# A change to a kernel

A Trainium2 kernel in raw Bass. Each change is traced through the code before it is run; then its result is given, and at the end why.

## The inputs

From the reference program:

~~~python
kernel_name = 'mk_seq_postln_d1_jaxref_r2_ef2616'
_drawn_inputs = setup_inputs
def setup_inputs(seed: int=0):
    np.random.seed(seed)
    _w = jnp.asarray
    def _L0_attn_setup():
        import jax, jax.numpy as jnp
        import numpy as np
        B, N, D = (4, 2048, 512)
        H, M = (16, 128)
        DH = D // H
        def _feature_map(t, omega):
            t_omega = jnp.einsum('bhnd,dm->bhnm', t, omega)
            norm_sq = 0.5 * jnp.sum(t * t, axis=-1, keepdims=True)
            return jnp.exp(t_omega - norm_sq)
        key = jax.random.key(seed)
        ks = jax.random.split(key, 6)
        x = jax.random.normal(ks[0], (B, N, D), dtype=jnp.float32)
        Wqkv = jax.random.normal(ks[1], (D, 3 * D), dtype=jnp.float32) * 0.02
        bqkv = jnp.zeros((3 * D,), dtype=jnp.float32)
        Wout = jax.random.normal(ks[2], (D, D), dtype=jnp.float32) * 0.02
        bout = jnp.zeros((D,), dtype=jnp.float32)
        omega = jax.random.normal(ks[3], (DH, M), dtype=jnp.float32)
        return {'x': x, 'Wqkv': Wqkv, 'bqkv': bqkv, 'Wout': Wout, 'bout': bout, 'omega': omega}
    _L0_attn_in = _L0_attn_setup()
    def _L0_ffn_setup():
        import jax, jax.numpy as jnp
        import numpy as np
        R = 64
        key = jax.random.key(seed)
        k1, k2, k3 = jax.random.split(key, 3)
        B, S, D_IN, D_OUT = (8, 2048, 512, 512)
        x = jax.random.normal(k1, (B, S, D_IN), dtype=jnp.float32)
        weight = jax.random.normal(k2, (D_OUT, D_IN), dtype=jnp.float32) * (1.0 / np.sqrt(D_IN))
        disha = jax.random.normal(k3, (R, D_OUT), dtype=jnp.float32) * 0.01
        return {'x': x, 'weight': weight, 'disha': disha}
    _L0_ffn_in = _L0_ffn_setup()
    _d = {'L0_attn_x': _L0_attn_in['x'], 'L0_attn_Wqkv': _L0_attn_in['Wqkv'], 'L0_attn_bqkv': _L0_attn_in['bqkv'], 'L0_attn_Wout': _L0_attn_in['Wout'], 'L0_attn_bout': _L0_attn_in['bout'], 'L0_attn_omega': _L0_attn_in['omega'], 'L0_ffn_weight': _L0_ffn_in['weight'], 'L0_ffn_disha': _L0_ffn_in['disha']}
    _x0 = _d['L0_attn_x']
    _d['L0_attn_x'] = jax.random.normal(jax.random.fold_in(jax.random.key(seed), 1), (8, 2048, 512), dtype=_x0.dtype)
    del _x0
    return _d
def setup_inputs(seed=0):
    import zlib
    import numpy as np
    out = dict(_drawn_inputs(seed))
    spreads = {'L0_attn_bqkv': (0.0, 0.1), 'L0_attn_bout': (0.0, 0.1)}
    factors = {}
    for name, (base, spread) in spreads.items():
        noise = np.random.default_rng([zlib.crc32(name.encode()), seed]).standard_normal(out[name].shape)
        drawn = base * np.exp(spread * noise) if base else spread * noise
        out[name] = jnp.asarray(drawn.astype(out[name].dtype))
    for name, factor in factors.items():
        out[name] = (out[name] * factor).astype(out[name].dtype)
    return out
~~~

## The kernel

This version passes the check below. Parts that the changes do not touch are left out, as marked.

~~~python
from contextlib import ExitStack
import concourse.bass as bass
from concourse import mybir
F32 = mybir.dt.float32
F16 = mybir.dt.float16
BF16 = mybir.dt.bfloat16
ALU = mybir.AluOpType
ACT = mybir.ActivationFunctionType
B, N, D = 8, 2048, 512
H, M = 16, 128
DH = D // H
P = 128
CHUNK = 512
CPB = N // CHUNK
TPC = CHUNK // P
KB = D // P
G = D // P
HPG = H // G
HALF = CHUNK // 2
W1 = DH + 1
WS = 16.0
NORM_MIN = -60000.0
STACK = 98
NORM_STEP = P // H
MOVES = 16 * (3 * HPG + 2)
LN_EPS = 1e-5
DEN_EPS = 1e-6
ORDER = """
KP0. KF7' KP0 QN' KF8' KV6' Z0' FF1'. KV7' FF1' AT2' KF9' KV8' KP1. NM6' KP1 KF10' NM7' WO2'. KV9'
WO2' AT3' QF0 KF11' KP2. Y2' KV10' Z1' KP2 QP0. KF12' KV11' QF1 QP0 WO3'. KV12' QF2 KF13' WO3' YT2'
KP3. KF14' QF3 KP3 KV13' QF4 KF15' QP1. KV14' Y3' QF5 KN QF6 QP1 FF2'. QF7 KV15' FF2' KFIN' VP0.
YT3' Z2' VP0 NM0 FF3'. FF3' NM1 VP1. AT0 NM2 VP1 QF8 Z3' KF0 NM3 QP2. QP2 KF1 WO0. KV0 QF9 WO0 KF2
VP2. AT1 KV1 QF10 Y0 VP2 KF3 QF11 WO1. QF12 YT0 KV2 QF13 WO1 QF14 QP3. KF4 QF15 XS QP3 KV3 Y1 VP3.
VP3 KV4 FF0. KF5 NM4 FF0 YT1 KV5 KF6 NM5
"""
ORDER_FIRST = """
KP0. KF4' KP0 KV3' KF5' KP1. KFIN' KV4' KF6' KP1 KV5' KF7' KP2. KV6' KF8' KP2 KV7' KF9' KP3. KV8' KF10'
# ... lines 38 to 40 left out
ORDER_K = """
KP0. KF4' KP0 KV3' KF5' KP1. KV4' KF6' KP1 KV5' KF7' KP2. KV6' KF8' KV7' KF9' KP2 KV8' KF10' KP3. KV9' KF11'
KV10' KF12' KP3 KV11' KF13' KV12' KF14' VP0. KV13' KF15' KV14' KN VP0 KV15' VP1. VP1 VP2. VP2 XS KF0
VP3. KF1 KV0 VP3 KF2 KV1 KF3 KV2
"""
ORDER_LAST = """
QN' FF1'. AT2' KF7' NM6' FF1' KV6' KF8' KV7' KF9' Z0' WO2'. KV8' NM7' KF10' KV9' WO2' AT3' KF11' Z1'
QP0. KV10' KF12' QP0 KV11' KV12' Y2' QF0 KF13' KF14' WO3'. YT2' KV13' WO3' QP1. KF15' KV14' QF1 QP1
QF2 Y3' FF2'. YT3' KV15' QF3 KFIN' FF2' QF4 QP2. QF5 QP2 QF6 QF7 Z2' QP3. NM0 QP3 NM1 FF3'. AT0 FF3'
NM2 QF8 NM3 WO0. Z3' QF9 WO0 AT1 QF10 QF11 WO1. Y0 QF12 WO1 QF13 YT0 QF14 QF15 FF0. Y1 FF0 NM4 YT1
NM5
"""
def pieces(text):
    out = []
    for word in text.split():
        kind = word.rstrip(".'0123456789")
        index = int(word[len(kind):].rstrip(".'") or 0)
        halved = kind in ("KP", "VP", "QP", "WO", "FF")
        out.append((kind, index, "first" if word.endswith(".") else "last" if halved else "all",
                    int("'" in word)))
    return out
def later(order, kinds):
    keyed = [(n + kinds.get(p[0], 0) + (0.5 if p[0] in kinds else 0), p) for n, p in enumerate(order)]
    return [p for _, p in sorted(keyed, key=lambda x: x[0])]
PE_ORDERS = [pieces(text) for text in (ORDER_FIRST, ORDER, ORDER_LAST, ORDER_K)]
ENDED = [[p for p in order if p[2] != "first"] for order in PE_ORDERS]
DVE_LAGS = {"AT": 1, "FF": 1, "KF": 1, "KP": 1, "QF": 1, "QN": 2, "QP": 1, "VP": 1, "WO": 2, "YT": 2, "Z": 1}
DVE_ORDERS = [later(order, DVE_LAGS) for order in ENDED]
SP_ORDERS = 4 * [pieces("""
XT NRQ' ST0' ST1' STK LX1 LX0 NRK ST2' ST3' LX3 LX2 STQ
""")]
A_KINDS = ("KP", "VP", "KN", "KF", "KV", "KFIN", "XS", "XT", "STK", "NRK")
Q_KINDS = ("QP", "QN", "STQ", "NRQ")
def build(nc, xt, x, wqkv, bqk, bv, wout, bout, omega, wffn, disha, out):
    ctx = ExitStack()
    with ctx:
        def sb(name, shape, dt):
            return ctx.enter_context(nc.sbuf_tensor(name, shape, dt))
        def ps(name):
            return ctx.enter_context(nc.psum_tensor(name, [P, 512], F32))
        def sem(name):
            return ctx.enter_context(nc.semaphore(name))
        wqkv_hi, wqkv_lo = (sb(f"wqkv_{s}", [P, KB, 3 * D], F16) for s in ("hi", "lo"))
        wout_hi, wout_lo = (sb(f"wout_{s}", [P, KB, D], F16) for s in ("hi", "lo"))
        wffn_hi, wffn_lo = (sb(f"wffn_{s}", [P, KB, D], F16) for s in ("hi", "lo"))
        xt_f = sb("xt_f", [P, KB, CHUNK], F32)
        xt_hi, xt_lo = (sb(f"xt_{s}", [P, CPB, KB, CHUNK], F16) for s in ("hi", "lo"))
# ... lines 88 to 91 left out
        squares = {s: sb(f"squares_{s}", [P, G, CHUNK], F32) for s in "kq"}
# ... lines 93 to 101 left out
        attn = sb("attn", [P, D], F32)
        at_hi, at_lo = (sb(f"at_{s}", [P, KB, P], F16) for s in ("hi", "lo"))
        yt_hi, yt_lo = (sb(f"yt_{s}", [P, 2, KB, P], F16) for s in ("hi", "lo"))
        rows = sb("rows", [P, TPC, D], F32)
        stats = sb("stats", [P, 2, 6], F32)
        mean_var = sb("mean_var", [P, 2, 2, 2], F32)
        rstd = sb("rstd", [P, 2, 2], F32)
        minus_half = sb("minus_half", [P, 1], F32)
        bias_qk = sb("bias_qk", [P, 2 * G], F32)
        bias_qk16 = sb("bias_qk16", [P, 2 * G], F32)
# ... lines 112 to 114 left out
        omega_s = sb("omega_s", [P, M], F16)
        norm_w = sb("norm_w", [P, 32], F32)
        ident = sb("ident", [P, P], F32)
        w_stage = q_feat[:, :, :].rearrange("p h n -> p (h n)").rearrange("p (s n) -> p s n", s=2)
        w_place = [w_stage[:, 0, 0:3 * D], w_stage[:, 1, 0:3 * D]] + \
            [squares[s][:, :, :].rearrange("p g n -> p (g n)")[:, 0:3 * D] for s in "kq"] + \
            [w_stage[:, 0, :], w_stage[:, 1, :]]
        kv_f = squares["k"][:, :, :].rearrange("p g n -> p (g n)")[:, 0:H * W1].rearrange(
# ... lines 123 to 125 left out
        kv_ps = [ps("kv_ps0"), ps("kv_ps1")]
        bank_a, bank_kf = ps("bank_a"), ps("bank_kf")
        bank_qf, bank_nm = ps("bank_qf"), ps("bank_nm")
        bank_x, bank_y = ps("bank_x"), ps("bank_y")
        def bank_of(b, c, kind, i):
            if kind in ("KP", "VP", "KN"):
                if isinstance(b, int) and b == 0:
                    return bank_x if kind == "KN" and shared(b, c) else bank_a if kind == "KN" else bank_y if i % 2 else bank_a
                return bank_a
            return bank_y if kind in ("WO", "FF") else bank_x
        def heads(bank):
            return bank[:, 0:8 * W1].rearrange("p (h w) -> p h w", w=W1)
        SETUP_JOBS = KB + 2
        names = """const_loaded w_hi w_ready pool_const dve_const setup kp_done vp_done kn_done kf_done kv_done
            k_hi k_sq k_lo v_hi_done v_lo_done kn_hi kn_lo k_exp kfl kfin fin_a fin_b fin_c k_stacked
            qp_done qn_done qf_done nm_done at_done wo_done yt_done ff_done q_hi q_sq q_lo qn_hi qn_lo
            q_exp qfl q_stacked den_done rec_done normed at_hi_done at_lo_done yt_hi_done yt_lo_done
            xb_done r1_done st1 ag1 var1 rstd1 y_done r2_done st2 ag2 var2 rstd2 z_done
            xt_loaded xt_hi_done xt_lo_done dve_waited sp_waited""".split()
        S = {n: sem(n) for n in names}
        w_loaded = [sem(f"w_loaded{n}") for n in range(SETUP_JOBS)]
        x_loaded = [sem(f"x_loaded{t}") for t in range(TPC)]
        stored = [sem(f"stored{t}") for t in range(TPC)]
        def wait(eng, name, value):
            if not isinstance(value, int) or value > 0:
                eng.wait_ge(S[name] if isinstance(name, str) else name, value)
        def chunk_of(b, c, kind, back=0):
            first = 0 if kind in A_KINDS else CPB - 1 if kind in Q_KINDS else CPB
            return CPB * b + c - back - first
        def runs(b, c, kind, back=0):
            return not isinstance(b, int) or 0 <= chunk_of(b, c, kind, back) < B * CPB
        def order_at(b, c):
            if not isinstance(b, int):
                return 1
            return 3 if b < 0 or b == 0 and c < CPB - 1 else 0 if b == 0 else 2 if b >= B else 1
        def shared(b, c):
            return order_at(b, c) == 3
        def slots(eng, orders, step):
            def slot(b, c):
                for kind, i, what, back in orders[order_at(b, c)]:
                    if runs(b, c, kind, back) and (kind != "KFIN" or (c - back) % CPB == CPB - 1):
                        step(b, c - back, kind, i, what)
            def iteration(b):
                for c in range(CPB):
                    slot(b, c)
            for b in range(B + 1):
                iteration(b)
            slot(B, CPB)
        block = ctx.enter_context(nc.Block())
        @block.sync
        def _(sp):
            def load_xt(k):
                sp.dma_start(xt_f[:, :, :], xt[k, :, :, :]).then_inc(S["xt_loaded"], 16)
# ... lines 179 to 193 left out
            def carry():
                sp.sem_inc(S["sp_waited"], 1)
            def load_x(b, c, t, n):
                tile = TPC * n + t
                wait(sp, stored[t], 16 * n)
                carry()
                sp.dma_start(rows[:, t, :], x[tile if isinstance(b, int) else sp.snap(tile), :, :]
                             ).then_inc(x_loaded[t], 16)
            def store(b, c, t, n):
                tile = TPC * n + t
                wait(sp, "z_done", tile + 1)
                carry()
                sp.dma_start(out[tile if isinstance(b, int) else sp.snap(tile), :, :], rows[:, t, :]
                             ).then_inc(stored[t], 16)
            def stack_up(s, n, name):
                def rows_of(row, t):
                    for j in range(HPG):
                        sp.dma_start(stack[s][DH * row:DH * (row + 1), :, j, :],
                                     t[DH * j:DH * (j + 1), :, :]).then_inc(S[name], 16)
# ... lines 213 to 219 left out
            def stack_norms(s, n, name):
                wait(sp, f"{s}n_lo", n + 1)
                for r in range(2):
                    sp.dma_start(stack[s][96 + r:97 + r, :, :, :].rearrange("p g j n -> p (g j) n"),
                                 half_norm[0:P:NORM_STEP, r, :]).then_inc(S[name], 16)
            def step(b, c, kind, i, what):
                kA, j, jq = 4 * b + c, 4 * b - 4 + c, 4 * b - 3 + c
                if kind == "XT":
                    n = (kA + 1) % (B * CPB)
                    n = n if isinstance(b, int) else sp.snap(n)
                    wait(sp, "xt_lo_done", kA + 1)
                    carry()
                    load_xt(n)
                elif kind == "STK":
                    stack_up("k", kA, "k_stacked")
                elif kind == "NRK":
                    stack_norms("k", kA, "k_stacked")
                elif kind == "STQ":
                    stack_up("q", jq, "q_stacked")
                elif kind == "NRQ":
                    stack_norms("q", jq, "q_stacked")
                elif kind == "LX":
                    load_x(b, c, i, j)
                elif kind == "ST":
                    store(b, c, i, j)
            slots(sp, SP_ORDERS, step)
            for t in range(TPC):
                sp.wait_ge(stored[t], 16 * B * CPB)
            sp.wait_ge(S["xt_loaded"], 16 * (B * CPB + 1))
        @block.tensor
        def _(pe):
            pe.wait_ge(S["setup"], 1)
            pe.wait_ge(S["pool_const"], 2)
            FREED = {"KP": ("k_lo", 4), "VP": ("v_lo_done", 4), "KN": ("kn_lo", 1), "QP": ("q_lo", 4),
                     "QN": ("qn_lo", 1), "AT": ("at_lo_done", 4), "YT": ("yt_lo_done", 4),
                     "WO": ("r1_done", 4), "FF": ("r2_done", 4)}
            def bank_free(b, c, kind, i):
                bank = bank_of(b, c, kind, i)
                order = ENDED[order_at(b, c)]
                at = next(n for n, p in enumerate(order) if p[:2] == (kind, i))
                there, order = c + order[at][3], order[:at]
                while not isinstance(b, int) and there > -CPB or isinstance(b, int) and CPB * b + there >= 0:
                    for k, n, _, back in reversed(order):
                        where = b + there // CPB if isinstance(b, int) else b
                        if k in FREED and bank_of(where, there % CPB, k, n) is bank and runs(b, there, k, back):
                            name, per = FREED[k]
                            wait(pe, name, per * chunk_of(b, there, k, back) + n + 1)
                            return
                    there -= 1
                    order = ENDED[order_at(b + there // CPB if isinstance(b, int) else b, there % CPB)]
            def twelve(bank, parts, what, done):
                at = [(kb, s, m) for kb in range(KB) for s, m in (("hi", "hi"), ("lo", "hi"), ("hi", "lo"))]
                for n in (range(0, 6) if what == "first" else range(6, 12)):
                    lhs, rhs = parts(*at[n])
                    last = nc.tensor.matmul(bank[:, :], lhs, rhs, start=n == 0, stop=n == 11)
                if what == "last":
                    last.then_inc(S[done], 1)
            w3, xt_p = {"hi": wqkv_hi, "lo": wqkv_lo}, {"hi": xt_hi, "lo": xt_lo}
            at_p, wo_p = {"hi": at_hi, "lo": at_lo}, {"hi": wout_hi, "lo": wout_lo}
            yt_p, wf_p = [{"hi": yt_hi[:, u, :, :], "lo": yt_lo[:, u, :, :]} for u in range(2)], {"hi": wffn_hi, "lo": wffn_lo}
            def norms(bank, done):
                for g in range(G):
                    last = nc.tensor.matmul(bank[32 * g:32 * (g + 1), :],
                                            norm_w[:, :], squares[done[0]][:, g, :], start=True, stop=True,
                                            skip_group_check=True)
                last.then_inc(S[done], 1)
            def step(b, c, kind, i, what):
# ... lines 287 to 303 left out
                elif kind == "KF":
                    t, g = i // G, i % G
                    if i == 0:
                        wait(pe, "k_stacked", MOVES * (kA + 1))
                    wait(pe, "k_exp", 16 * kA + i)
                    for jj in range(HPG):
                        last = nc.tensor.matmul(bank_kf[:, M * jj:M * (jj + 1)],
                                                stack["k"][0:STACK, g, jj, P * t:P * (t + 1)],
                                                omega_s[0:STACK, :], start=True, stop=True)
                    last.then_inc(S["kf_done"], 1)
                elif kind == "KV":
                    t, g = i // G, i % G
                    if g == 0:
                        wait(pe, "v_lo_done", TPC * kA + t + 1)
                    if i == 0 and c == 0:
                        wait(pe, "kfin", b)
                    wait(pe, "kfl", 16 * kA + i + 1)
                    for jj in range(HPG):
                        h = HPG * g + jj
# ... lines 323 to 342 left out
                elif kind == "QN":
                    wait(pe, "q_sq", G * (jq + 1))
                    bank_free(b, c, kind, i)
                    norms(bank_of(b, c, kind, i), "qn_done")
                elif kind == "QF":
                    half, pair = i // 8, i % 8
                    if i == 0:
                        wait(pe, "q_stacked", MOVES * (j + 1))
                    wait(pe, "q_exp", 16 * j + i)
                    for e in range(2):
                        hh = 2 * pair + e
                        last = nc.tensor.matmul(bank_qf[:, HALF * e:HALF * (e + 1)], omega_s[0:STACK, :],
                                                stack["q"][0:STACK, hh % G, hh // G,
                                                           HALF * half:HALF * (half + 1)],
                                                start=True, stop=True)
                    last.then_inc(S["qf_done"], 1)
                elif kind == "NM":
                    t, u = i // 2, i % 2
                    wait(pe, "qfl", 16 * j + 8 * (t // 2 + 1))
                    if i == 0:
                        wait(pe, "kfin", b)
                    wait(pe, "normed", 8 * j + i)
                    for hl in range(8):
                        h = 8 * u + hl
                        hh = G * (h % HPG) + h // HPG
                        pos = slice(P * (t % 2), P * (t % 2 + 1))
                        o = bank_nm[:, W1 * hl:W1 * (hl + 1)]
                        nc.tensor.matmul(o, q_feat_hi[:, hh, pos], kv_hi[:, h, :], start=True, stop=False)
                        nc.tensor.matmul(o, q_feat_hi[:, hh, pos], kv_lo[:, h, :], start=False, stop=False)
                        last = nc.tensor.matmul(o, q_feat_lo[:, hh, pos], kv_hi[:, h, :], start=False,
                                                stop=True)
                    last.then_inc(S["nm_done"], 1)
                elif kind in ("AT", "YT"):
                    if kind == "AT":
                        wait(pe, "normed", 8 * j + 2 * i + 2)
                    else:
                        wait(pe, "y_done", TPC * j + i + 1)
                    bank_free(b, c, kind, i)
                    src = attn[:, :] if kind == "AT" else rows[:, i, :]
                    for kb in range(KB):
                        last = nc.tensor.transpose(bank_x[:, P * kb:P * (kb + 1)],
                                                   src[:, P * kb:P * (kb + 1)], ident[:, :])
                    last.then_inc(S["at_done" if kind == "AT" else "yt_done"], 1)
                elif kind in ("WO", "FF"):
                    if what == "first":
                        wait(pe, "at_lo_done" if kind == "WO" else "yt_lo_done", TPC * j + i + 1)
                        bank_free(b, c, kind, i)
                    l, r = (at_p, wo_p) if kind == "WO" else (yt_p[i % 2], wf_p)
# ... lines 391 to 394 left out
        def _(act):
# ... lines 396 to 403 left out
            def square(s, bank, i, first_bias):
                m = first_bias + i
                nc.scalar.activation(squares[s][:, i, :], bank[:, :], ACT.Square,
                                     bias=bias_qk[:, m:m + 1], scale=1.0 / WS).then_inc(S[f"{s}_sq"], 1)
            def step(b, c, kind, i, what):
                kA, j, jq = 4 * b + c, 4 * b - 4 + c, 4 * b - 3 + c
                if kind == "KP":
                    project("k", bank_of(b, c, kind, i), kA, i, G)
                    if i == 0:
                        wait(act, "kn_done", kA)
                        if c == 1:
                            wait(act, "kfin", b)
                    square("k", bank_of(b, c, kind, i), i, G)
                elif kind == "QP":
                    project("q", bank_x, jq, i, 0)
                    if i == 0:
                        wait(act, "qn_done", jq)
                    square("q", bank_x, i, 0)
                elif kind == "VP":
                    wait(act, "vp_done", TPC * kA + i + 1)
                    if i == 0:
                        wait(act, "kv_done", 16 * kA)
                    nc.scalar.activation(v_hi[:, i, :, 0:DH],
                                         bank_of(b, c, kind, i)[:, :].rearrange("p (h d) -> p h d", d=DH),
                                         ACT.Copy).then_inc(S["v_hi_done"], 1)
                elif kind == "KF":
                    wait(act, "kf_done", 16 * kA + i + 1)
                    wait(act, "kv_done", 16 * kA + i - 1)
                    nc.scalar.activation(k_feat[:, i % 2, :], bank_kf[:, :], ACT.Exp,
                                         scale=1.0 / WS).then_inc(S["k_exp"], 1)
                elif kind == "QF":
                    wait(act, "qf_done", 16 * j + i + 1)
                    if isinstance(b, int) and j == 0 and i == 0:
                        wait(act, "w_ready", SETUP_JOBS)
                    if i % 8 == 0:
                        wait(act, "nm_done", 8 * j + i // 2)
                    pair = i % 8
                    nc.scalar.activation(q_feat[:, 2 * pair:2 * pair + 2, :],
                                         bank_qf[:, :].rearrange("p (e n) -> p e n", e=2), ACT.Exp,
                                         scale=1.0 / WS).then_inc(S["q_exp"], 1)
                elif kind == "AT":
                    wait(act, "at_done", TPC * j + i + 1)
                    wait(act, "wo_done", TPC * j + i)
                    nc.scalar.activation(at_hi[:, :, :], bank_x[:, :].rearrange("p (k n) -> p k n", k=KB),
                                         ACT.Copy).then_inc(S["at_hi_done"], 1)
                elif kind == "YT":
                    wait(act, "yt_done", TPC * j + i + 1)
                    wait(act, "ff_done", TPC * j + i - 1)
                    nc.scalar.activation(yt_hi[:, i % 2, :, :], bank_x[:, :].rearrange("p (k n) -> p k n", k=KB),
                                         ACT.Copy).then_inc(S["yt_hi_done"], 1)
            slots(act, ENDED, step)
        @block.vector
        def _(dve):
# ... lines 457 to 464 left out
            def split_x(slot, k):
                wait(dve, "xt_loaded", 16 * (k + 1))
                v.tensor_copy(xt_hi[:, slot, :, :], xt_f[:, :, :]).then_inc(S["xt_hi_done"], 1)
            def split_w(n, hi, lo):
                v.tensor_scalar(hi, w_place[n], WS, None, ALU.mult).then_inc(S["w_hi"], 1)
                dve.wait_ge(S["w_hi"], n + 1)
                v.scalar_tensor_tensor(out=lo, in0=w_place[n], scalar=WS, in1=hi, op0=ALU.mult,
                                       op1=ALU.subtract).then_inc(S["w_ready"], 1)
# ... lines 473 to 478 left out
            v.tensor_copy(omega_s[0:96, :], omega_f[0:96, :]).then_inc(S["dve_const"], 1)
            v.tensor_scalar(bias_qk16[:, :], bias_qk[:, :], WS, None, ALU.mult).then_inc(S["dve_const"], 1)
            v.tensor_scalar(bias_v16[:, :], bias_v16[:, :], WS, None, ALU.mult).then_inc(S["dve_const"], 1)
            dve.wait_ge(S["dve_const"], 11)
            v.tensor_tensor(omega_s[64:96, :], omega_f[64:96, :], omega_s[64:96, :],
                            ALU.subtract).then_inc(S["dve_const"], 1)
            dve.wait_ge(S["dve_const"], 12)
            dve.wait_ge(S["w_ready"], KB)
            v.memset(den[:, :, :], 1.0).then_inc(S["setup"], 1)
            for n, hi, lo in ((KB, wout_hi, wout_lo), (KB + 1, wffn_hi, wffn_lo)):
                dve.wait_ge(w_loaded[n], 16)
                if n == KB + 1:
                    for kb in range(KB):
                        at = w_place[n][:, D * kb:D * (kb + 1)]
                        v.tensor_tensor(at, at, attn[:, :], ALU.add).then_inc(S["dve_const"], 1)
                    dve.wait_ge(S["dve_const"], 12 + KB)
                split_w(n, *(w[:, :, :].rearrange("p k n -> p (k n)") for w in (hi, lo)))
            def stats_of(src, ln, u, before, value, s_name, a_name, v_name, n):
                dve.wait_ge(before, value)
                v.bn_stats(stats[:, ln, :], src).then_inc(S[s_name], 1)
                dve.wait_ge(S[s_name], n)
                dve.sem_inc(S["dve_waited"], 1)
                v.bn_aggr(mean_var[:, ln, u, :], stats[:, ln, :]).then_inc(S[a_name], 1)
                dve.wait_ge(S[a_name], n)
                v.tensor_scalar(mean_var[:, ln, u, 1:2], mean_var[:, ln, u, 1:2], LN_EPS, None,
                                ALU.add).then_inc(S[v_name], 1)
            def t_low(s, bank, n, i, first_bias):
                wait(dve, f"{s}_sq", G * n + i + 1)
                if i == 0:
                    wait(dve, f"{s}_stacked", MOVES * n)
                m = first_bias + i
                v.scalar_tensor_tensor(out=t_lo[s][:, i, :], in0=bank[:, :], scalar=bias_qk16[:, m:m + 1],
                                       in1=t_hi[s][:, i, :], op0=ALU.add,
                                       op1=ALU.subtract).then_inc(S[f"{s}_lo"], 1)
            def norm_parts(s, bank, n, k_moved, q_moved):
                wait(dve, f"{s}n_done", n + 1)
                wait(dve, "k_stacked", MOVES * k_moved)
# ... lines 516 to 522 left out
            def step(b, c, kind, i, what):
# ... lines 524 to 553 left out
                elif kind == "KFIN":
# ... lines 555 to 567 left out
                    for uu in range(2):
                        dst = kv_f[:, 8 * uu:8 * uu + 8, 0:DH]
                        v.tensor_tensor(dst, heads(kv_ps[uu])[:, :, 0:DH], dst, ALU.add).then_inc(S["fin_b"], 1)
                    wait(dve, "fin_b", 2 * done + 2)
                    v.tensor_copy(kv_hi[:, :, :], kv_f[:, :, :]).then_inc(S["fin_c"], 1)
                    wait(dve, "fin_c", done + 1)
                    v.tensor_tensor(kv_lo[:, :, :], kv_f[:, :, :], kv_hi[:, :, :],
                                    ALU.subtract).then_inc(S["kfin"], 1)
                elif kind == "NM":
                    t, uu = i // 2, i % 2
                    m = 8 * j + i + 1
                    wait(dve, "nm_done", m)
                    src = heads(bank_nm)
                    v.tensor_scalar(den[:, 0, :], src[:, :, DH:W1].rearrange("p h o -> p (h o)"), DEN_EPS,
                                    None, ALU.add).then_inc(S["den_done"], 1)
                    wait(dve, "den_done", m)
                    v.reciprocal(den[:, 1, :], den[:, 0, :]).then_inc(S["rec_done"], 1)
                    wait(dve, "rec_done", m)
                    if uu == 0:
                        wait(dve, "at_done", TPC * j + t)
                    v.tensor_tensor(attn[:, 256 * uu:256 * (uu + 1)].rearrange("p (h d) -> p h d", d=DH),
                                    src[:, :, 0:DH],
# ... lines 590 to 595 left out
                elif kind == "YT":
                    wait(dve, "yt_hi_done", n)
                    v.tensor_tensor(yt_lo[:, u, :, :], bank_x[:, :].rearrange("p (k n) -> p k n", k=KB),
                                    yt_hi[:, u, :, :], ALU.subtract).then_inc(S["yt_lo_done"], 1)
                elif kind == "WO":
                    wait(dve, "wo_done", n)
                    wait(dve, "xb_done", n)
                    v.scalar_tensor_tensor(out=rows[:, i, :], in0=bank_y[:, :], scalar=1.0 / WS / WS,
                                           in1=rows[:, i, :], op0=ALU.mult,
                                           op1=ALU.add).then_inc(S["r1_done"], 1)
                    stats_of(rows[:, i, :], 0, u, S["r1_done"], n, "st1", "ag1", "var1", n)
                elif kind == "Y":
                    wait(dve, "rstd1", n)
                    v.tensor_scalar(rows[:, i, :], rows[:, i, :], mean_var[:, 0, u, 0:1], rstd[:, 0, u:u + 1],
                                    ALU.subtract, ALU.mult).then_inc(S["y_done"], 1)
                elif kind == "FF":
                    wait(dve, "ff_done", n)
                    v.scalar_tensor_tensor(out=rows[:, i, :], in0=bank_y[:, :], scalar=1.0 / WS,
                                           in1=rows[:, i, :], op0=ALU.mult,
                                           op1=ALU.add).then_inc(S["r2_done"], 1)
                    stats_of(rows[:, i, :], 1, u, S["r2_done"], n, "st2", "ag2", "var2", n)
                elif kind == "Z":
                    wait(dve, "rstd2", n)
                    v.tensor_scalar(rows[:, i, :], rows[:, i, :], mean_var[:, 1, u, 0:1], rstd[:, 1, u:u + 1],
                                    ALU.subtract, ALU.mult).then_inc(S["z_done"], 1)
                elif kind == "XS":
                    wait(dve, "qp_done", G * (kA - 2))
                    split_x((c + 1) % CPB, kA + 1)
            slots(dve, DVE_ORDERS, step)
        @block.gpsimd
        def _(pool):
            nc.gpsimd.memset(ident[:, :], 0.0).then_inc(S["pool_const"], 1)
            pool.wait_ge(S["pool_const"], 1)
            nc.gpsimd.affine_select(out=ident[:, :], in_=ident[:, :], compare_op=ALU.not_equal, fill=1.0,
                                    base=0, pattern=[[-1, P]], channel_multiplier=1
# ... lines 631 to 633 left out
            def split_x_low(slot, k):
                wait(pool, "xt_hi_done", k + 1)
                for kb in range(KB):
                    last = nc.gpsimd.tensor_tensor(xt_lo[:, slot, kb, :], xt_f[:, kb, :],
                                                   xt_hi[:, slot, kb, :], ALU.subtract)
                last.then_inc(S["xt_lo_done"], 1)
            def add_bias(j, t):
                wait(pool, x_loaded[t], 16 * (j + 1))
                nc.gpsimd.tensor_tensor(rows[:, t, :], rows[:, t, :], bias_out[:, :],
                                        ALU.add).then_inc(S["xb_done"], 1)
            split_x_low(0, 0)
            BIAS_BEHIND = (("NM", 0), ("NM", 2), ("QF", 12), ("NM", 4))
            def step(b, c, kind, i, what):
                kA, j = 4 * b + c, 4 * b - 4 + c
                if kind in ("WO", "FF"):
                    ln = 0 if kind == "WO" else 1
                    wait(pool, f"var{ln + 1}", TPC * j + i + 1)
                    nc.gpsimd.tensor_tensor(rstd[:, ln, i % 2:i % 2 + 1], mean_var[:, ln, i % 2, 1:2],
                                            minus_half[:, :], ALU.pow).then_inc(S[f"rstd{ln + 1}"], 1)
                elif (kind, i) in BIAS_BEHIND:
                    add_bias(j, BIAS_BEHIND.index((kind, i)))
                elif kind == "XS":
                    split_x_low((c + 1) % CPB, kA + 1)
            slots(pool, ENDED, step)
_OUT_SHAPE = (B, N, D)
def kernel(**inputs):
# ... lines 660 to 674 left out
        "wffn": _np.ascontiguousarray(_np.asarray(inputs["L0_ffn_weight"]).T),
        "disha": _np.ascontiguousarray(inputs["L0_ffn_disha"]),
    }
    nc = _bacc.Bacc("TRN2", target_bir_lowering=False, num_devices=1)
    args = [nc.dram_tensor(n, a.shape, mybir.dt.from_np(a.dtype), kind="ExternalInput").ap()
            for n, a in arrays.items()]
    out = nc.dram_tensor("out", (n_tiles, P, D), F32, kind="ExternalOutput").ap()
# ... lines 682 to 685 left out
~~~

## The check

Each version is built for the chip and then run in the instruction-level simulator with its race detector on. The run must end, and the outputs must be finite and agree with the reference within bounds. A version can fail by a data race, a semaphore race, a deadlock, NaN or inf, wrong values, a read of memory that it has not written, or a refusal by the build. The simulator fills memory that was never written with NaN and refuses most reads of bytes that still belong to an earlier tile.

## Change 1, to the kernel above

~~~diff
--- before.py
+++ after.py
@@ -26,12 +26,12 @@
 LN_EPS = 1e-5
 DEN_EPS = 1e-6
 ORDER = """
-KP0. KF7' KP0 QN' KF8' KV6' Z0' FF1'. KV7' FF1' AT2' KF9' KV8' KP1. NM6' KP1 KF10' NM7' WO2'. KV9'
-WO2' AT3' QF0 KF11' KP2. Y2' KV10' Z1' KP2 QP0. KF12' KV11' QF1 QP0 WO3'. KV12' QF2 KF13' WO3' YT2'
-KP3. KF14' QF3 KP3 KV13' QF4 KF15' QP1. KV14' Y3' QF5 KN QF6 QP1 FF2'. QF7 KV15' FF2' KFIN' VP0.
-YT3' Z2' VP0 NM0 FF3'. FF3' NM1 VP1. AT0 NM2 VP1 QF8 Z3' KF0 NM3 QP2. QP2 KF1 WO0. KV0 QF9 WO0 KF2
-VP2. AT1 KV1 QF10 Y0 VP2 KF3 QF11 WO1. QF12 YT0 KV2 QF13 WO1 QF14 QP3. KF4 QF15 XS QP3 KV3 Y1 VP3.
-VP3 KV4 FF0. KF5 NM4 FF0 YT1 KV5 KF6 NM5
+KP0. KF7' Z0' KP0 QN' KF8' KV6' FF1'. KV7' FF1' AT2' KF9' KV8' KP1. NM6' KP1 Z1' KF10' NM7' WO2'. KV9'
+WO2' AT3' QF0 KF11' KP2. KV10' KP2 QP0. KF12' KV11' QF1 QP0 WO3'. KV12' QF2 KF13' WO3' YT2' KP3. KF14'
+QF3 KP3 KV13' QF4 KF15' QP1. KV14' QF5 KN QF6 QP1 FF2'. QF7 KV15' FF2' KFIN' VP0. YT3' VP0 QP2. NM0 Z2'
+QP2 FF3'. NM1 FF3' VP1. AT0 NM2 VP1 Z3' QF8 KF0 NM3 KF1 WO0. KV0 QF9 WO0 KF2 VP2. AT1 KV1 QF10 VP2 KF3
+QF11 WO1. QF12 YT0 KV2 QF13 WO1 QF14 QP3. KF4 QF15 XS QP3 KV3 VP3. YT1 VP3 KV4 FF0. KF5 NM4 FF0 KV5 KF6
+NM5
 """
 ORDER_FIRST = """
 KP0. KF4' KP0 KV3' KF5' KP1. KFIN' KV4' KF6' KP1 KV5' KF7' KP2. KV6' KF8' KP2 KV7' KF9' KP3. KV8' KF10'
@@ -42,13 +42,18 @@
 KP0. KF4' KP0 KV3' KF5' KP1. KV4' KF6' KP1 KV5' KF7' KP2. KV6' KF8' KV7' KF9' KP2 KV8' KF10' KP3. KV9' KF11'
 KV10' KF12' KP3 KV11' KF13' KV12' KF14' VP0. KV13' KF15' KV14' KN VP0 KV15' VP1. VP1 VP2. VP2 XS KF0
 VP3. KF1 KV0 VP3 KF2 KV1 KF3 KV2
+WM
 """
 ORDER_LAST = """
-QN' FF1'. AT2' KF7' NM6' FF1' KV6' KF8' KV7' KF9' Z0' WO2'. KV8' NM7' KF10' KV9' WO2' AT3' KF11' Z1'
-QP0. KV10' KF12' QP0 KV11' KV12' Y2' QF0 KF13' KF14' WO3'. YT2' KV13' WO3' QP1. KF15' KV14' QF1 QP1
-QF2 Y3' FF2'. YT3' KV15' QF3 KFIN' FF2' QF4 QP2. QF5 QP2 QF6 QF7 Z2' QP3. NM0 QP3 NM1 FF3'. AT0 FF3'
-NM2 QF8 NM3 WO0. Z3' QF9 WO0 AT1 QF10 QF11 WO1. Y0 QF12 WO1 QF13 YT0 QF14 QF15 FF0. Y1 FF0 NM4 YT1
-NM5
+Z0' QN' FF1'. AT2' KF7' NM6' FF1' KV6' KF8' KV7' KF9' Z1' WO2'. KV8' NM7' KF10' KV9' WO2' AT3' KF11'
+QP0. KV10' KF12' QP0 KV11' KV12' QF0 KF13' KF14' WO3'. YT2' KV13' WO3' QP1. KF15' KV14' QF1 QP1 QF2 FF2'.
+YT3' KV15' QF3 FF2' KFIN' QF4 QP2. QF5 QP2 QF6 QF7 Z2' QP3. NM0 QP3 NM1 FF3'. AT0 FF3' NM2 QF8 NM3 Z3'
+QF9 WO0. QF10 WO0 AT1 QF11 QF12 WO1. YT0 QF13 WO1 QF14 QF15 FF0. YT1 FF0 NM4 NM5
+"""
+ORDER_Q = """
+QN' Z0' FF1'. AT2' NM6' FF1' NM7' QP0. QF0 Z1' QP0 WO2'. QF1 WO2' AT3' QF2 WO3'. YT2' QF3 WO3' QP1. QF4 QP1
+FF2'. QF5 QF6 YT3' FF2' QP2. QF7 QP2 Z2' NM0 FF3'. NM1 FF3' AT0 NM2 NM3 QF8 QP3. QF9 QP3 Z3' WO0. QF10 WO0
+AT1 QF11 QF12 WO1. YT0 QF13 WO1 QF14 QF15 FF0. NM4 YT1 FF0 NM5
 """
 def pieces(text):
     out = []
@@ -62,14 +67,14 @@
 def later(order, kinds):
     keyed = [(n + kinds.get(p[0], 0) + (0.5 if p[0] in kinds else 0), p) for n, p in enumerate(order)]
     return [p for _, p in sorted(keyed, key=lambda x: x[0])]
-PE_ORDERS = [pieces(text) for text in (ORDER_FIRST, ORDER, ORDER_LAST, ORDER_K)]
+PE_ORDERS = [pieces(text) for text in (ORDER_FIRST, ORDER, ORDER_LAST, ORDER_K, ORDER_Q)]
 ENDED = [[p for p in order if p[2] != "first"] for order in PE_ORDERS]
-DVE_LAGS = {"AT": 1, "FF": 1, "KF": 1, "KP": 1, "QF": 1, "QN": 2, "QP": 1, "VP": 1, "WO": 2, "YT": 2, "Z": 1}
+DVE_LAGS = {"AT": 1, "FF": 1, "KF": 1, "KFIN": 1, "KP": 1, "QF": 1, "QN": 2, "QP": 1, "VP": 1, "WO": 1, "YT": 1}
 DVE_ORDERS = [later(order, DVE_LAGS) for order in ENDED]
-SP_ORDERS = 4 * [pieces("""
+SP_ORDERS = 5 * [pieces("""
 XT NRQ' ST0' ST1' STK LX1 LX0 NRK ST2' ST3' LX3 LX2 STQ
 """)]
-A_KINDS = ("KP", "VP", "KN", "KF", "KV", "KFIN", "XS", "XT", "STK", "NRK")
+A_KINDS = ("KP", "VP", "KN", "KF", "KV", "KFIN", "XS", "XT", "STK", "NRK", "WM")
 Q_KINDS = ("QP", "QN", "STQ", "NRQ")
 def build(nc, xt, x, wqkv, bqk, bv, wout, bout, omega, wffn, disha, out):
     ctx = ExitStack()
@@ -105,7 +110,9 @@
         rows = sb("rows", [P, TPC, D], F32)
         stats = sb("stats", [P, 2, 6], F32)
         mean_var = sb("mean_var", [P, 2, 2, 2], F32)
-        rstd = sb("rstd", [P, 2, 2], F32)
+        floor = sb("floor", [P, 2], F32)
+        rstd = sb("rstd", [P, 2], F32)
+        shift = sb("shift", [P, 2], F32)
         minus_half = sb("minus_half", [P, 1], F32)
         bias_qk = sb("bias_qk", [P, 2 * G], F32)
         bias_qk16 = sb("bias_qk16", [P, 2 * G], F32)
@@ -116,6 +123,7 @@
         norm_w = sb("norm_w", [P, 32], F32)
         ident = sb("ident", [P, P], F32)
         w_stage = q_feat[:, :, :].rearrange("p h n -> p (h n)").rearrange("p (s n) -> p s n", s=2)
+        ones = squares["q"][:, 0, 0:P]
         w_place = [w_stage[:, 0, 0:3 * D], w_stage[:, 1, 0:3 * D]] + \
             [squares[s][:, :, :].rearrange("p g n -> p (g n)")[:, 0:3 * D] for s in "kq"] + \
             [w_stage[:, 0, :], w_stage[:, 1, :]]
@@ -140,7 +148,7 @@
             k_hi k_sq k_lo v_hi_done v_lo_done kn_hi kn_lo k_exp kfl kfin fin_a fin_b fin_c k_stacked
             qp_done qn_done qf_done nm_done at_done wo_done yt_done ff_done q_hi q_sq q_lo qn_hi qn_lo
             q_exp qfl q_stacked den_done rec_done normed at_hi_done at_lo_done yt_hi_done yt_lo_done
-            xb_done r1_done st1 ag1 var1 rstd1 y_done r2_done st2 ag2 var2 rstd2 z_done
+            xb_done r1_done st1 ag1 floor_done st2 ag2 var2 rstd2 z_done w_summed w_mean w_even pool_pow
             xt_loaded xt_hi_done xt_lo_done dve_waited sp_waited""".split()
         S = {n: sem(n) for n in names}
         w_loaded = [sem(f"w_loaded{n}") for n in range(SETUP_JOBS)]
@@ -157,7 +165,11 @@
         def order_at(b, c):
             if not isinstance(b, int):
                 return 1
-            return 3 if b < 0 or b == 0 and c < CPB - 1 else 0 if b == 0 else 2 if b >= B else 1
+            if b == B:
+                return 4 if alone(b, c) else 2
+            return 3 if b < 0 or b == 0 and c < CPB - 1 else 0 if b == 0 else 1
+        def alone(b, c):
+            return b == B and c > 0
         def shared(b, c):
             return order_at(b, c) == 3
         def slots(eng, orders, step):
@@ -252,7 +264,7 @@
             pe.wait_ge(S["pool_const"], 2)
             FREED = {"KP": ("k_lo", 4), "VP": ("v_lo_done", 4), "KN": ("kn_lo", 1), "QP": ("q_lo", 4),
                      "QN": ("qn_lo", 1), "AT": ("at_lo_done", 4), "YT": ("yt_lo_done", 4),
-                     "WO": ("r1_done", 4), "FF": ("r2_done", 4)}
+                     "WO": ("r1_done", 4), "FF": ("z_done", 4)}
             def bank_free(b, c, kind, i):
                 bank = bank_of(b, c, kind, i)
                 order = ENDED[order_at(b, c)]
@@ -311,6 +323,13 @@
                                                 stack["k"][0:STACK, g, jj, P * t:P * (t + 1)],
                                                 omega_s[0:STACK, :], start=True, stop=True)
                     last.then_inc(S["kf_done"], 1)
+                elif kind == "WM":
+                    if kA == 0:
+                        wait(pe, "w_summed", KB)
+                        for kb in range(KB):
+                            last = nc.tensor.matmul(bank_nm[:, :], ones, w_place[KB + 1][:, D * kb:D * (kb + 1)],
+                                                    start=kb == 0, stop=kb == KB - 1)
+                        last.then_inc(S["w_mean"], 1)
                 elif kind == "KV":
                     t, g = i // G, i % G
                     if g == 0:
@@ -348,10 +367,12 @@
                     half, pair = i // 8, i % 8
                     if i == 0:
                         wait(pe, "q_stacked", MOVES * (j + 1))
-                    wait(pe, "q_exp", 16 * j + i)
+                    paired = alone(b, c)
+                    wait(pe, "q_exp", 16 * j + (max(i - 1, 0) if paired else i))
+                    bank = bank_kf if paired and i % 2 else bank_qf
                     for e in range(2):
                         hh = 2 * pair + e
-                        last = nc.tensor.matmul(bank_qf[:, HALF * e:HALF * (e + 1)], omega_s[0:STACK, :],
+                        last = nc.tensor.matmul(bank[:, HALF * e:HALF * (e + 1)], omega_s[0:STACK, :],
                                                 stack["q"][0:STACK, hh % G, hh // G,
                                                            HALF * half:HALF * (half + 1)],
                                                 start=True, stop=True)
@@ -361,12 +382,14 @@
                     wait(pe, "qfl", 16 * j + 8 * (t // 2 + 1))
                     if i == 0:
                         wait(pe, "kfin", b)
-                    wait(pe, "normed", 8 * j + i)
+                    paired = alone(b, c)
+                    wait(pe, "normed", 8 * j + (max(i - 1, 0) if paired else i))
+                    bank = kv_ps[0] if paired and i % 2 else bank_nm
                     for hl in range(8):
                         h = 8 * u + hl
                         hh = G * (h % HPG) + h // HPG
                         pos = slice(P * (t % 2), P * (t % 2 + 1))
-                        o = bank_nm[:, W1 * hl:W1 * (hl + 1)]
+                        o = bank[:, W1 * hl:W1 * (hl + 1)]
                         nc.tensor.matmul(o, q_feat_hi[:, hh, pos], kv_hi[:, h, :], start=True, stop=False)
                         nc.tensor.matmul(o, q_feat_hi[:, hh, pos], kv_lo[:, h, :], start=False, stop=False)
                         last = nc.tensor.matmul(o, q_feat_lo[:, hh, pos], kv_hi[:, h, :], start=False,
@@ -376,7 +399,7 @@
                     if kind == "AT":
                         wait(pe, "normed", 8 * j + 2 * i + 2)
                     else:
-                        wait(pe, "y_done", TPC * j + i + 1)
+                        wait(pe, "r1_done", TPC * j + i + 1)
                     bank_free(b, c, kind, i)
                     src = attn[:, :] if kind == "AT" else rows[:, i, :]
                     for kb in range(KB):
@@ -439,8 +462,13 @@
                         wait(act, "nm_done", 8 * j + i // 2)
                     pair = i % 8
                     nc.scalar.activation(q_feat[:, 2 * pair:2 * pair + 2, :],
-                                         bank_qf[:, :].rearrange("p (e n) -> p e n", e=2), ACT.Exp,
+                                         (bank_kf if alone(b, c) and i % 2 else bank_qf)[:, :].rearrange(
+                                             "p (e n) -> p e n", e=2), ACT.Exp,
                                          scale=1.0 / WS).then_inc(S["q_exp"], 1)
+                elif kind == "Z":
+                    wait(act, "rstd2", TPC * j + i + 1)
+                    nc.scalar.activation(rows[:, i, :], bank_y[:, :], ACT.Identity, bias=shift[:, i % 2:i % 2 + 1],
+                                         scale=rstd[:, i % 2:i % 2 + 1]).then_inc(S["z_done"], 1)
                 elif kind == "AT":
                     wait(act, "at_done", TPC * j + i + 1)
                     wait(act, "wo_done", TPC * j + i)
@@ -487,21 +515,30 @@
             v.memset(den[:, :, :], 1.0).then_inc(S["setup"], 1)
             for n, hi, lo in ((KB, wout_hi, wout_lo), (KB + 1, wffn_hi, wffn_lo)):
                 dve.wait_ge(w_loaded[n], 16)
-                if n == KB + 1:
-                    for kb in range(KB):
-                        at = w_place[n][:, D * kb:D * (kb + 1)]
-                        v.tensor_tensor(at, at, attn[:, :], ALU.add).then_inc(S["dve_const"], 1)
-                    dve.wait_ge(S["dve_const"], 12 + KB)
-                split_w(n, *(w[:, :, :].rearrange("p k n -> p (k n)") for w in (hi, lo)))
-            def stats_of(src, ln, u, before, value, s_name, a_name, v_name, n):
-                dve.wait_ge(before, value)
+                if n == KB:
+                    split_w(n, *(w[:, :, :].rearrange("p k n -> p (k n)") for w in (hi, lo)))
+            v.memset(ones, 1.0 / D).then_inc(S["dve_const"], 1)
+            for kb in range(KB):
+                at = w_place[KB + 1][:, D * kb:D * (kb + 1)]
+                v.tensor_tensor(at, at, attn[:, :], ALU.add).then_inc(S["dve_const"], 1)
+            dve.wait_ge(S["dve_const"], 13 + KB)
+            dve.wait_ge(S["pool_const"], 2)
+            for kb in range(KB):
+                at = w_place[KB + 1][:, D * kb + P * kb:D * kb + P * (kb + 1)]
+                v.tensor_tensor(at, at, ident[:, :], ALU.add).then_inc(S["w_summed"], 1)
+            def even_w():
+                dve.wait_ge(S["w_mean"], 1)
+                for kb in range(KB):
+                    at = w_place[KB + 1][:, D * kb:D * (kb + 1)]
+                    v.tensor_tensor(at, at, bank_nm[:, :], ALU.subtract).then_inc(S["w_even"], 1)
+                dve.wait_ge(S["w_even"], KB)
+                split_w(KB + 1, *(w[:, :, :].rearrange("p k n -> p (k n)") for w in (wffn_hi, wffn_lo)))
+            def stats_of(src, ln, u, s_name, a_name, n):
                 v.bn_stats(stats[:, ln, :], src).then_inc(S[s_name], 1)
                 dve.wait_ge(S[s_name], n)
                 dve.sem_inc(S["dve_waited"], 1)
                 v.bn_aggr(mean_var[:, ln, u, :], stats[:, ln, :]).then_inc(S[a_name], 1)
                 dve.wait_ge(S[a_name], n)
-                v.tensor_scalar(mean_var[:, ln, u, 1:2], mean_var[:, ln, u, 1:2], LN_EPS, None,
-                                ALU.add).then_inc(S[v_name], 1)
             def t_low(s, bank, n, i, first_bias):
                 wait(dve, f"{s}_sq", G * n + i + 1)
                 if i == 0:
@@ -577,7 +614,7 @@
                     t, uu = i // 2, i % 2
                     m = 8 * j + i + 1
                     wait(dve, "nm_done", m)
-                    src = heads(bank_nm)
+                    src = heads(kv_ps[0] if alone(b, c) and i % 2 else bank_nm)
                     v.tensor_scalar(den[:, 0, :], src[:, :, DH:W1].rearrange("p h o -> p (h o)"), DEN_EPS,
                                     None, ALU.add).then_inc(S["den_done"], 1)
                     wait(dve, "den_done", m)
@@ -603,21 +640,21 @@
                     v.scalar_tensor_tensor(out=rows[:, i, :], in0=bank_y[:, :], scalar=1.0 / WS / WS,
                                            in1=rows[:, i, :], op0=ALU.mult,
                                            op1=ALU.add).then_inc(S["r1_done"], 1)
-                    stats_of(rows[:, i, :], 0, u, S["r1_done"], n, "st1", "ag1", "var1", n)
-                elif kind == "Y":
-                    wait(dve, "rstd1", n)
-                    v.tensor_scalar(rows[:, i, :], rows[:, i, :], mean_var[:, 0, u, 0:1], rstd[:, 0, u:u + 1],
-                                    ALU.subtract, ALU.mult).then_inc(S["y_done"], 1)
+                    wait(dve, "r1_done", n)
+                    wait(dve, "var2", n - 2)
+                    stats_of(rows[:, i, :], 0, u, "st1", "ag1", n)
+                    v.tensor_scalar(floor[:, u:u + 1], mean_var[:, 0, u, 1:2], LN_EPS, WS * WS * LN_EPS,
+                                    ALU.add, ALU.mult).then_inc(S["floor_done"], 1)
                 elif kind == "FF":
                     wait(dve, "ff_done", n)
-                    v.scalar_tensor_tensor(out=rows[:, i, :], in0=bank_y[:, :], scalar=1.0 / WS,
-                                           in1=rows[:, i, :], op0=ALU.mult,
-                                           op1=ALU.add).then_inc(S["r2_done"], 1)
-                    stats_of(rows[:, i, :], 1, u, S["r2_done"], n, "st2", "ag2", "var2", n)
-                elif kind == "Z":
-                    wait(dve, "rstd2", n)
-                    v.tensor_scalar(rows[:, i, :], rows[:, i, :], mean_var[:, 1, u, 0:1], rstd[:, 1, u:u + 1],
-                                    ALU.subtract, ALU.mult).then_inc(S["z_done"], 1)
+                    wait(dve, "rstd2", n - 2)
+                    stats_of(bank_y[:, :], 1, u, "st2", "ag2", n)
+                    wait(dve, "floor_done", n)
+                    v.tensor_tensor(mean_var[:, 1, u, 1:2], mean_var[:, 1, u, 1:2], floor[:, u:u + 1],
+                                    ALU.add).then_inc(S["var2"], 1)
+                elif kind == "WM":
+                    if kA == 0:
+                        even_w()
                 elif kind == "XS":
                     wait(dve, "qp_done", G * (kA - 2))
                     split_x((c + 1) % CPB, kA + 1)
@@ -645,11 +682,15 @@
             BIAS_BEHIND = (("NM", 0), ("NM", 2), ("QF", 12), ("NM", 4))
             def step(b, c, kind, i, what):
                 kA, j = 4 * b + c, 4 * b - 4 + c
-                if kind in ("WO", "FF"):
-                    ln = 0 if kind == "WO" else 1
-                    wait(pool, f"var{ln + 1}", TPC * j + i + 1)
-                    nc.gpsimd.tensor_tensor(rstd[:, ln, i % 2:i % 2 + 1], mean_var[:, ln, i % 2, 1:2],
-                                            minus_half[:, :], ALU.pow).then_inc(S[f"rstd{ln + 1}"], 1)
+                if kind == "FF":
+                    u = i % 2
+                    wait(pool, "var2", TPC * j + i + 1)
+                    wait(pool, "z_done", TPC * j + i - 1)
+                    nc.gpsimd.tensor_tensor(rstd[:, u:u + 1], mean_var[:, 1, u, 1:2], minus_half[:, :],
+                                            ALU.pow).then_inc(S["pool_pow"], 1)
+                    wait(pool, "pool_pow", TPC * j + i + 1)
+                    nc.gpsimd.tensor_scalar(shift[:, u:u + 1], mean_var[:, 1, u, 0:1], rstd[:, u:u + 1], -1.0,
+                                            ALU.mult, ALU.mult).then_inc(S["rstd2"], 1)
                 elif (kind, i) in BIAS_BEHIND:
                     add_bias(j, BIAS_BEHIND.index((kind, i)))
                 elif kind == "XS":
@@ -675,7 +716,7 @@
         "wffn": _np.ascontiguousarray(_np.asarray(inputs["L0_ffn_weight"]).T),
         "disha": _np.ascontiguousarray(inputs["L0_ffn_disha"]),
     }
-    nc = _bacc.Bacc("TRN2", target_bir_lowering=False, num_devices=1)
+    nc = _bacc.Bacc("TRN2", target_bir_lowering=False, num_devices=1, dynamic_dma_scratch_size=4096)
     args = [nc.dram_tensor(n, a.shape, mybir.dt.from_np(a.dtype), kind="ExternalInput").ap()
             for n, a in arrays.items()]
     out = nc.dram_tensor("out", (n_tiles, P, D), F32, kind="ExternalOutput").ap()
~~~

### Trace

1. The diff, hunk by hunk.
 - Orders: `ORDER`, `ORDER_LAST` rewritten without Y. `ORDER_K` gains WM. `ORDER_Q` is new. `PE_ORDERS` has five entries, so do `SP_ORDERS`; `DVE_LAGS` is altered.
 - Buffers: `floor`, `rstd` [P,2], `shift`; `ones` is a view of `squares["q"]`.
 - Semaphores: `y_done`, `var1`, `rstd1`, `r2_done` go; `floor_done`, `w_summed`, `w_mean`, `w_even`, `pool_pow` come.
 - `order_at`: index 4 where `alone(b, c)` holds, which is b == 8 and c > 0.
 - `FREED["FF"]` becomes `z_done`.
 - PE: WM into `bank_nm`; QF alternates `bank_qf`/`bank_kf`, NM alternates `bank_nm`/`kv_ps[0]` when alone; YT waits `r1_done`.
 - ACT: Z writes `rows` from `bank_y`. DVE: weight centring, `floor`, `var2`. Pool: power, then `shift`. DMA scratch is set to 4096.

2. Mathematics. Is LN1 folded correctly? With W' = W + disha term + I, WM multiplies `ones` (1/512) by W' over four kb blocks, so `bank_nm` holds each column's mean over the input dimension. Subtracting it makes r1·W'' equal (r1 − mean)·W'. The bank carries a factor of 16, and z = (B − mean)/sqrt(var B + 256·eps·(var1 + eps)). The line `LN_EPS, WS * WS * LN_EPS, ALU.add, ALU.mult` forms exactly that floor. `shift` is −mean·rstd, and ACT computes func(scale·in + bias). The values agree.

3. Setup. `ones` overwrites `squares["q"]`, the stage of weight block 3. `dve.wait_ge(S["w_ready"], KB)` comes before it. The count `13 + KB` is the old 12 + KB plus the one memset. WM waits `w_summed` 4, and `even_w` waits `w_mean` before overwriting the operand. kA == 0 only in slot (0,0), so WM works once. The next writer of `squares["q"]` is ACT's QP square, behind a `qp_done` from a PE instruction after WM; TensorE matmuls complete in program order. ACT's first QF exp waits `w_ready` 6 before it writes `q_feat` over the stage. The first NM into `bank_nm` is behind `qfl`, which follows from that exp. Closed.

4. Statistics buffers, tile t (n = t+1, u = t%2). WO waits `var2` n−2, so tile t−2 has read `floor[u]`. FF waits `rstd2` n−2, so Pool has read `mean_var[:,1,u]` for tile t−2. Pool waits `z_done` t−1, so ACT has used `rstd[u]` and `shift[u]` for t−2. FF waits `floor_done` n before the add. Each same-engine chain (`st1`, `ag1`, `pool_pow`) has its wait. These close.

5. `rows` and `bank_y`. Z writes `rows` behind `rstd2` ← `var2` ← `ff_done`, which follows the YT transposes on PE. The next `bank_y` matmul waits `z_done` for an FF. In `ORDER`, ACT reaches Z2' before `FF3'.` needs it, and DVE's FF2 (lag 1) precedes KFIN and NM0. No cycle shows there.

6. Paired banks. In slot (8,1), j = 29. QF1 waits `q_exp` 464 and writes `bank_kf`; QF3 waits 466, so QF1's exp is done. NM1 uses `kv_ps[0]` after NM0 of slot (8,0) waited `kfin` 8. NM6' and NM7' arrive with c = 0, so PE and DVE both take `bank_nm` for them. Closed.

7. `step` receives `c - back`. What does `bank_free` make of that now that b == 8 has two orders? It does `order = ENDED[order_at(b, c)]`, finds `at`, then restores the real slot only in `there = c + order[at][3]`. In slot (8,1), `slot` runs `orders[order_at(8, 1)]` = 4, `ORDER_Q`. A primed piece there calls `bank_free` with c = 0, and `order_at(8, 0)` = 2, `ORDER_LAST`. Before the change, both lookups gave 2. The search thus walks an order other than the one being executed.

8. Each primed piece of slot (8,1), predecessor sought against predecessor real:
 - QN': both look back to YT1 of slot (8,0). Same.
 - FF1': FF0, same. WO2': FF1', same. AT2': QN', same.
 - AT3': executed order is `QP0. QF0 Z1' QP0 WO2'. QF1 WO2' AT3'`, so the last `bank_x` user is QP0. In `ORDER_LAST` the text is `WO2' AT3' KF11' QP0.`, so the prefix before AT3' holds AT2' as its last `bank_x` piece. The wait emitted is `at_lo_done` 4·28 + 2 + 1 = 115, not `q_lo` 4·30 + 0 + 1 = 121.
 - YT2': the search gives QP0, the real one is AT3'; WO3' has already waited `at_lo_done` 116, so this one is covered.
 - YT3': QP1 in both.

9. Is AT3' ordered after QP0's readers by something else? The readers are ACT's `square("q", bank_x, i, 0)` and DVE's `t_low` with `in0=bank[:, :]`, which increments `q_lo`. PE waits between QP0 and AT3':
 - QF1 is unprimed, c = 1, paired: `q_exp` 16·29 + 0, satisfied by the previous chunk.
 - WO2' waits `at_lo_done` 115 and, through `bank_free`, `z_done` for FF1', which is Z1'. ACT's sequence is QF0, Z1', QP0, so Z1' precedes the square.
 - AT3' waits `normed` 8·28 + 8 = 232, from NM7.
 DVE order in this slot: with ENDED positions NM7 5, QF0 6, Z1 7, QP0 8, QF1 9, WO2 10, AT3 11, the lag-1 key puts QP0 at 9.5; NM7 stays at 5. AT2's key is 3.5. So all DVE counts AT3' needs come before DVE's QP0 low part. None implies `q_lo` 121.
 `project` is partly left out, but it is a reader on ACT and cannot hold PE back.

10. Consequence. AT3' is `nc.tensor.transpose(bank_x[:, ...], ...)`, a TensorE write to all of `bank_x`, while ACT may read QP0's projection there for the square and DVE for `q_lo`. The Trainium skill's PSUM page says that a TensorE write and a ScalarE or VectorE access to one bank and quadrant must be kept apart by a semaphore, and that the chip does not arbitrate. Between this write and the reads there is no such edge in either direction: ACT's QP0 waits on `qp_done`, earlier than AT3', and DVE's waits on `q_sq`, which ACT's square raises.

11. Other slots. Slots (8,2) to (8,4) with back 1 give c = 1..3, index 4, matching what runs. Slot (8,0) gives c = −1, index 2, matching. Slot (b,0) for 1 ≤ b ≤ 7 gives index 1 on both sides. In slot (0,3) the primed PE pieces printed in part are KF, KV and KFIN kinds, and the KF and KV branches do not call `bank_free`. Only slot (8,1) is affected.

12. Other failures. Small tiles are added and the scratch is set explicitly, so no space fault is visible. Pool's new `tensor_scalar` works on SBUF only, and ACT's bias and scale are [P,1] SBUF operands. SP's `LX0` needs Z0' and Z1' only, so Pool's add before FF3' does not close a cycle. No deadlock appears before slot (8,1).

13. Weighing: the arithmetic, the pairing and the setup hold. The missing edge between QP0's readers and AT3' in slot (8,1) exists on every schedule, whatever the timing, since `bank_free` emits the wrong wait. The forecast is that the race detector reports a data race on `bank_x`.

Verdict before the run: it fails with a data race (chance of passing: 7 in 100).

### Result

The version failed with a data race.

~~~text
PsumBankConflict: PSUM bank conflict (core 0): PE WRITE(bank_x) and the earlier Activation READ(bank_x) both use PSUM bank 6, partitions 0-31, and nothing orders them: the earlier instruction is Activation instruction #1946 and engine PE is only synchronized with Activation instructions through #1944.
Prior Instruction I-34919 : ACT Activation wait:S[qn_done]>=30 out=[dt.float32@squares_q_set:[[2048, 128], [1, 512]]] in=[dt.float32@bank_x_set:[[512, 128], [1, 512]], dt.float32@bias_qk_set:[[8, 128], [1, 1]], 0.0625, 0] func=ActivationFunctionType.Square  update:S[q_sq]++1
Current Instruction I-28911 :  PE Matmult wait:S[at_lo_done]>=115 out=[dt.float32@bank_x_set:[[512, 128], [1, 128]]] in=[dt.float32@ident_set:[[128, 128], [1, 128]], dt.float32@attn_set:[[512, 128], [1, 128]]] start_tensor_calc=True stop_tensor_calc=True is_transpose=True tile_size=(128, 128) tile_position=(0, 0) 
~~~

## Trying a fix

Steps 7 to 9 found it: the transpose waiting at_lo_done>=115 is AT3' of slot (8,1); the Square waiting qn_done>=30 is QP0, jq 30. `bank_free` must search the order of the executing slot, c plus back, so this wait becomes q_lo 121.

~~~diff
--- before.py
+++ after.py
@@ -268,7 +268,8 @@
             def bank_free(b, c, kind, i):
                 bank = bank_of(b, c, kind, i)
-                order = ENDED[order_at(b, c)]
-                at = next(n for n, p in enumerate(order) if p[:2] == (kind, i))
-                there, order = c + order[at][3], order[:at]
+                order, at, late = next((ENDED[order_at(b, c + late)], n, late) for late in (0, 1)
+                                       for n, p in enumerate(ENDED[order_at(b, c + late)])
+                                       if p[:2] == (kind, i) and p[3] == late)
+                there, order = c + late, order[:at]
                 while not isinstance(b, int) and there > -CPB or isinstance(b, int) and CPB * b + there >= 0:
                     for k, n, _, back in reversed(order):
~~~

Each piece runs once per chunk, so only the executing slot matches both its index and its prime. AT3' then waits for q_lo 121, which follows ACT's square and DVE's low part. DVE places QP0 before WO2 and AT3, and ACT's QP0 needs only Z1' before it, so no cycle appears. Other slots keep their waits. A second fault behind this stop, likely in left-out lines or the new banks, is the main risk. Chance of passing: 80 in 100.

The patched version deadlocked.

~~~text
DeadlockException: Deadlock detected!
simulate(): machine quiescent with 7 timeline(s) still parked — deadlock:
  Core 0: DVE waits for PE, PE waits for DVE.
  Core 0: DVE is stuck at I-43529 (TensorScalarPtr, kernel.py:619): nm_done (Sem128) is 236 and must be >= 237. PE I-29234 (Matmult, kernel.py:396) would add 1, but comes 24 instructions after I-29210, where PE is stuck; 19 more instructions would add to it.
  Core 0: PE is stuck at I-29210 (EventSemaphore, just before kernel.py:394): qfl (Sem139) is 479 and must be >= 480. DVE I-43536 (TensorTensor, kernel.py:590) would add 1, but comes 4 instructions after I-43529, where DVE is stuck; 32 more instructions would add to it.
[cut]
~~~

### A second try, on top of the first

The run passed the `bank_x` stop, so that race is gone; a deadlock it hid shows, before the cut. DVE wants nm_done 237 = 8·29 + 4 + 1: NM4 in slot (8,1). PE sits before that matmul and wants qfl 480 = 16·29 + 16, the sixteenth QF, but DVE has supplied 479. Change 1's `ORDER_Q` has `QF15 FF0. NM4 YT1`. `ENDED` drops `FF0.`, so NM4 stands one place after QF15; `later` adds 1.5 to QF and nothing to NM, so DVE takes NM4 before QF15. A repair must put another ended piece between them. Moving YT1 ahead of NM4 does this for every engine at once, while changing `DVE_LAGS` would disturb other orders too. The other texts keep QF7 before NM0 and QF15 before NM4 on DVE.

~~~diff
--- before.py
+++ after.py
@@ -54,5 +54,5 @@
 QN' Z0' FF1'. AT2' NM6' FF1' NM7' QP0. QF0 Z1' QP0 WO2'. QF1 WO2' AT3' QF2 WO3'. YT2' QF3 WO3' QP1. QF4 QP1
 FF2'. QF5 QF6 YT3' FF2' QP2. QF7 QP2 Z2' NM0 FF3'. NM1 FF3' AT0 NM2 NM3 QF8 QP3. QF9 QP3 Z3' WO0. QF10 WO0
-AT1 QF11 QF12 WO1. YT0 QF13 WO1 QF14 QF15 FF0. NM4 YT1 FF0 NM5
+AT1 QF11 QF12 WO1. YT0 QF13 WO1 QF14 QF15 FF0. YT1 NM4 FF0 NM5
 """
 def pieces(text):
~~~

DVE now sorts QF15, NM4, YT1, NM5, FF0, so qfl reaches 480 before DVE waits for nm_done 237. YT1 needs r1_done of WO1 and the low part of YT0, both earlier on DVE. NM5 on DVE precedes FF0, but PE's NM5 needs only normed through NM3, so no cycle follows. Slots (8,2) to (8,4) run this order too and have not been reached; a fault there remains the risk. Chance of passing: 84 in 100.

The patched version passed the check.

The pass confirms both hunks together; the patched version was not run on a chip. The patch cures both faults and gives up only NM4's place ahead of YT1. The second cause's "must put another ended piece between them" is too strong: a smaller QF lag would also reorder DVE. Its forecast's "needs only normed" omits `qfl` 480; the first forecast's "needs only Z1'" omits `qp_done` and `qn_done`.

## Why change 1 failed

Before a bank is written again, this wait or an earlier one must cover the last user in the order that the executing slot runs; that the executing slot may differ from the index follows from `slots`, which hands `step` the value `c - back`. Before the change slot (8,1) and the index (8,0) had one order, so `bank_free` read the right table. The second rule comes from `later`: a lagged piece must stay ahead of every piece whose PE work waits for it and whose DVE step waits for that PE work. The old `ORDER_LAST` kept this with `QF15 FF0. Y1 FF0 NM4`, two ended pieces between.

A chip would be exposed to the first fault: the PSUM page of the Trainium skill says a TensorE write meeting a ScalarE access in one bank and quadrant is not arbitrated, raises `PSUM_COLLISION` and mostly gives the reader wrong data. Whether the two overlap in time there is not run.

The trace in hindsight. The forecast of a data race was right, and steps 7 to 9 decided it. The numbers of step 9 hold on a recount: WO2' waits TPC·j + i + 1 = 115 with j = 28 and i = 2, and AT2', at index 2 of ended `ORDER_Q`, has the key 2 + 1 + 0.5 = 3.5. Step 8 says "Each primed piece" but omits WO3', FF2' and FF3'; for these both orders give the same predecessors, WO2', WO3' and FF2'. Step 12's "needs Z0' and Z1' only" holds among the Z pieces; in SP's order `LX0` also stands behind `XT`, `NRQ'` and `STK`.

The race hid a deadlock late in the same slot. Step 5 examined only `ORDER` for a cycle, step 9 sorted DVE's keys only around QP0, and step 12 stopped before slot (8,1), so QF15 against NM4 was never compared. Step 12 gave no space sum; the failing version did build, since it ran as far as the race. The patched version's pass settles the deadlock doubt for its own orders in the simulator, not for a chip. `project` was left out and not needed.

To carry over. When a schedule gains a new order table for some slots, check that code deriving waits from the tables looks up a carried-over piece in the slot that executes it, not in the slot its index names; then sort the new table with each engine's lags and check that no piece falls behind one that waits for it.
